# A change to a kernel

A Trainium2 kernel in raw Bass for eight cores. Each change is traced through the code before it is run; then its result is given, and at the end why.

## The inputs

From the reference program:

~~~python
kernel_name = 'mk_sandwich_d1_jaxref_1024_7984d3'
~~~

The reference program's inputs, by name, type and shape, before any split over the cores:

~~~text
L0_attn_hidden_state: float32 [32, 2048, 1024]
L0_attn_Wq: float32 [1024, 1024]
L0_attn_bq: float32 [1024]
L0_attn_Wk: float32 [1024, 1024]
L0_attn_bk: float32 [1024]
L0_attn_Wv: float32 [1024, 1024]
L0_attn_bv: float32 [1024]
L0_attn_Wo: float32 [1024, 1024]
L0_attn_bo: float32 [1024]
L0_ffn_W_r: float32 [1024, 1024]
L0_ffn_W_k: float32 [1024, 1024]
L0_ffn_W_v: float32 [1024, 1024]
L0_ffn_mu_r: float32 [1024]
L0_ffn_mu_k: float32 [1024]
~~~

## The kernel

This version passes the check below. Parts that the changes do not touch are left out, as marked.

~~~python
import numpy as np
import ml_dtypes
import concourse.bass as bass
import concourse.mybir as mybir
from concourse.bass_utils import run_bass_kernel_spmd
from contextlib import ExitStack
F32 = mybir.dt.float32
BF16 = mybir.dt.bfloat16
FP16 = mybir.dt.float16
AF = mybir.ActivationFunctionType
ALU = mybir.AluOpType
D = 1024
S = 2048
BS = 512
NB = S // BS
NSEQ = 4
NIT = NSEQ * NB
EPS = 1e-5
PITCH = 528
PAIRS = [0, 4, 1, 5, 2, 6, 3, 7]
WNAMES = ["wv", "wq", "wk", "wo", "wr", "wk2", "wv2"]
NCH = 5
CH = 2048
def slots_of(it):
    return [0, 1, 2, 4] if it % NB == 0 else [0, 1, 2, 3, 4]
def has(b):
    return 0 <= b < NIT
def build_core():
    nc = bass.Bass("TRN2", target_bir_lowering=False, dynamic_dma_scratch_size=1024)
    st = ExitStack()
    xin = nc.dram_tensor("x", [NSEQ * S, D], F32, kind="ExternalInput").ap()
    out = nc.dram_tensor("out", [NSEQ * S, D], F32, kind="ExternalOutput").ap()
    wdram = {n: nc.dram_tensor(n, [128, 8 * D], F32, kind="ExternalInput").ap() for n in WNAMES}
    cst_d = nc.dram_tensor("cst", [128, 40], F32, kind="ExternalInput").ap()
    bo_d = nc.dram_tensor("bo", [1, D], F32, kind="ExternalInput").ap()
    cos_d = nc.dram_tensor("cosd", [4, 128, S], F32, kind="ExternalInput").ap()
    sin_d = nc.dram_tensor("sind", [4, 128, S], F32, kind="ExternalInput").ap()
    tri_d = nc.dram_tensor("trid", [128, 256], BF16, kind="ExternalInput").ap()
    wbf = {n: nc.dram_tensor(n + "_bf", [128, 8 * D], BF16).ap() for n in ("wv", "wq", "wk", "wr", "wk2")}
    sb = lambda name, shape, dtype: st.enter_context(nc.sbuf_tensor(name, shape, dtype))
    ring = sb("ring", [128, NCH * CH], BF16)
    res = sb("res", [128, 8 * CH], BF16)
    qT = sb("qT", [128, 8 * BS], BF16)
    kT = [sb("kT%d" % i, [128, 8 * BS], BF16) for i in range(2)]
    vx = [sb("vx%d" % i, [128, 4 * 1040], BF16) for i in range(2)]
    P = [sb("P%d" % i, [128, 5120], BF16) for i in range(2)]
    aT = sb("aT", [128, 8 * BS], BF16)
    h2T = sb("h2T", [128, 8 * PITCH], BF16)
# ... lines 49 to 61 left out
    sinb = [sb("sinb%d" % i, [128, BS], F32)[:, :] for i in range(2)] + [P[1][:, 8 * BS:10 * BS].bitcast(F32)]
    um = [oa[i // 2][:, BS * (i % 2):BS * (i % 2 + 1)] for i in range(4)]
    bob = sb("bob", [128, D], F32)
    tri = sb("tri", [128, 256], BF16)
    cst = sb("csts", [128, 40], F32)
    bqs, bks, bvs, murs, muks = [cst[:, 8 * i:8 * i + 8] for i in range(5)]
    bvb = sb("bvb", [128, 8], BF16)
    small = sb("small", [128, 16 + 2 + 8 + 16 * 16], F32)
    omr, omk, neg4, mhalf = small[:, 0:8], small[:, 8:16], small[:, 16:17], small[:, 17:18]
    rc = [small[:, 18 + 4 * i:22 + 4 * i] for i in range(2)]
    lns = {}
    for k in range(4):
        for i in range(4):
            o = 26 + 16 * (4 * k + i)
            lns["xwyf"[k], i] = (small[:, o:o + 12], small[:, o + 12:o + 14], small[:, o + 14:o + 15],
                                 small[:, o + 15:o + 16])
    ps = lambda name, cols: st.enter_context(nc.psum_tensor(name, [128, cols], F32))
    sS = [ps("sA", 2 * BS), ps("sB", 2 * BS)]
    av = [ps("av0", BS), ps("av1", BS)]
    pj = [ps("pj0", BS), ps("pj1", BS)]
    sem = lambda name: st.enter_context(nc.semaphore(name))
    m_v, m_qk, m_sc, m_av = sem("m_v"), sem("m_qk"), sem("m_sc"), sem("m_av")
    m_r, m_k, m_f, m_wo, m_bf = sem("m_r"), sem("m_k"), sem("m_f"), sem("m_wo"), sem("m_bf")
    v_init, v_cst, v_bob = sem("v_init"), sem("v_cst"), sem("v_bob")
    v_rope, v_mask, v_rc, v_ao = sem("v_rope"), sem("v_mask"), sem("v_rc"), sem("v_ao")
    v_ka, v_fe, v_out, v_we = sem("v_ka"), sem("v_fe"), sem("v_out"), sem("v_we")
    v_hx, v_mix = sem("v_hx"), sem("v_mix")
    v_st = {k: sem("v_st_" + k) for k in "xwyf"}
    v_mv = {k: sem("v_mv_" + k) for k in "xwyf"}
    a_cast, a_v, a_exp, a_tanh, a_rel = sem("a_cast"), sem("a_v"), sem("a_exp"), sem("a_tanh"), sem("a_rel")
    a_on, a_hy, a_fn = sem("a_on"), sem("a_hy"), sem("a_fn")
    g_ve = {k: sem("g_ve_" + k) for k in "xwyf"}
    g_rs = {k: sem("g_rs_" + k) for k in "xwyf"}
    g_nm = {k: sem("g_nm_" + k) for k in "wyf"}
    g_rope, g_y, g_u, g_col, g_cast = sem("g_rope"), sem("g_y"), sem("g_u"), sem("g_col"), sem("g_cast")
    two = lambda name: [sem("%s%d" % (name, i)) for i in range(2)]
    d_cst, d_tri, d_bob = sem("d_cst"), sem("d_tri"), sem("d_bob")
    d_ring = [sem("d_ring%d" % i) for i in range(NCH)]
    d_stg = [sem("d_stg%d" % i) for i in range(6)]
    d_lat = [sem("d_lat%d" % i) for i in range(3)]
    d_wst, d_wlt = sem("d_wst"), two("d_wlt")
    d_x, d_x0, d_hf, d_hx, d_ax = two("d_x"), two("d_x0"), two("d_hf"), two("d_hx"), two("d_ax")
    d_cs = [sem("d_cs%d" % i) for i in range(3)]
    d_yo = two("d_yo")
    def view(t, off, dims):
        full = t[:, :]
        return bass.AP(full.tensor, off, [[full.shape[1], 128]] + dims)
    SC0 = [8 * sum(len(slots_of(i)) for i in range(it)) for it in range(NIT + 1)]
    def n_qk(it, p, wi, half):
        return 16 * it + 4 * p + 2 * wi + half + 1
    def n_rope(it, p, wi, half, q2):
        return 32 * it + 8 * p + 4 * wi + 2 * half + q2 + 1
    def n_ropeg(it, p, wi, q2):
        return 16 * it + 4 * p + 2 * wi + q2 + 1
    def n_sc(it, r, k):
        return SC0[it] + len(slots_of(it)) * r + k + 1
    def n_av(it, r, hd):
        return 16 * it + 2 * r + hd + 1
    def n_wo(it, j):
        return 8 * it + j + 1
    def n_mix(b, m):
        return 16 * b + m + 1
    def n_t(b, j):
        return 4 * b + j + 1
    def n_8(b, c):
        return 8 * b + c + 1
    def n_x(b, j, residual):
        if residual:
            before = 1 + 4 * b + (2 if b + 1 < NIT else 0)
        else:
            before = 0 if b == 0 else 1 + 4 * (b - 1)
        return 16 * (before + j // 2 + 1)
    def n_two(b, j):
        return 16 * (2 * b + j // 2 + 1)
    CS = [0, 1, 2, 0]
    def n_cs(b, p):
        return 32 * (2 * b + (2 if p == 3 else 1)) if CS[p] == 0 else 32 * (b + 1)
    NAMES = ["r%d" % i for i in range(8)] + ["v3"] + ["%s%d" % (w, p) for p in range(4) for w in "qk"]
    POINT = {n: i for i, n in enumerate(NAMES)}
    def at(it, name):
        return len(NAMES) * it + POINT[name]
    FIRST = [("wv", c) for c in range(4)] + [(n, c) for c in range(4) for n in ("wq", "wk")]
    LATE = [(n, c) for n in ("wo", "wk2", "wr", "wv2") for c in range(4)]
    uses, given, load_at = [], [], []
    def use(name, b, c, point):
        if has(b) and not (b == 0 and name in ("wq", "wk")):
            i = len(uses)
            first = at(0, "r0")
            if i > 0:
                first = max(first, load_at[i - 1])
            if i >= NCH:
                first = max(first, given[i - NCH])
            if b == 0 and (name, c) in LATE:
                first = max(first, at(0, "r%d" % (LATE.index((name, c)) // 2)))
            uses.append((name, b, c))
            given.append(point)
            load_at.append(first)
    for it in range(-1, NIT + 1):
# ... lines 160 to 162 left out
            use("wk2", it - 1, c, at(it, "r1" if c < 2 else "r2"))
        for c in range(4):
            use("wr", it - 1, c, at(it, "r3" if c < 2 else "r7"))
        for c in (0, 1):
            use("wv", it + 1, c, at(it, "v3"))
        for p in range(4):
            use("wq", it + 1, p, at(it, "q%d" % p))
            use("wk", it + 1, p, at(it, "k%d" % p))
    place = {u: i for i, u in enumerate(uses)}
    def chunk(name, b, c):
        if name in ("wo", "wv2"):
            return res, CH * (c + (4 if name == "wv2" else 0))
        if b == 0 and name in ("wq", "wk"):
            return res, CH * (2 * c + (1 if name == "wk" else 0))
        return ring, CH * (place[name, b, c] % NCH)
    def given_by(i):
        n, b, c = uses[i]
        if n == "wv":
            return m_v, n_8(b, 3 if c < 2 else 7)
        if n in ("wq", "wk"):
            return m_qk, n_qk(b, c, 0 if n == "wq" else 1, 1)
        if n == "wr":
            return m_r, n_8(b, 3 if c < 2 else 7)
        return m_k, n_8(b, 2 * c + 1)
    def stage(t):
        return t[:, 0:2 * CH].bitcast(F32)
    STAGE = [yb[:, 0:2 * D], yb[:, 2 * D:4 * D], stage(kact), stage(xr), stage(xk), stage(aT)]
    LSTAGE = [stage(xr), stage(xk), stage(tr)]
    def first_place(i):
        return ring[:, CH * i:CH * (i + 1)] if i < 4 else res[:, CH * (i - 4):CH * (i - 3)]
    def late_place(j):
        if j < 4:
            return res[:, CH * j:CH * (j + 1)]
        if j >= 12:
            return res[:, CH * (j - 8):CH * (j - 7)]
        return kact[:, CH * (j % 2):CH * (j % 2 + 1)]
    def load_weights(e, point):
        for i in range(4, len(uses)):
            if load_at[i] != point:
                continue
            n, b, c = uses[i]
            if b == 0 and (n, c) in LATE:
                j = LATE.index((n, c))
                e.wait_ge(d_wlt[j % 2], 16 * (j // 2 - 1))
            elif b == 1:
                e.wait_ge(d_wst, 16 * 12)
            dm = e.dma_start(out=ring[:, CH * (i % NCH):CH * (i % NCH + 1)], in_=wbf[n][:, CH * c:CH * (c + 1)])
            if i >= NCH:
                s, v = given_by(i - NCH)
                dm._wait_ge(s, v)
            dm.then_inc(d_ring[i % NCH], 16)
    def program_sync(e):
        def load_first(i):
            n, c = FIRST[i]
            dm = e.dma_start(out=STAGE[i % 6], in_=wdram[n][:, CH * c:CH * (c + 1)])
            if i >= 6:
                dm._wait_ge(a_cast, i - 5)
            dm.then_inc(d_stg[i % 6], 16)
        def store_first(i):
            n, c = FIRST[i]
            e.dma_start(out=wbf[n][:, CH * c:CH * (c + 1)], in_=first_place(i))._wait_ge(a_cast, i + 1).then_inc(d_wst, 16)
        def load_late(j):
            n, c = LATE[j]
            dm = e.dma_start(out=LSTAGE[j % 3], in_=wdram[n][:, CH * c:CH * (c + 1)])
            if j < 3:
                dm._wait_ge(a_cast, 12)
            else:
                dm._wait_ge(g_cast, j - 2)
            dm.then_inc(d_lat[j % 3], 16)
        def store_late(j):
            n, c = LATE[j]
            if 4 <= j < 12:
                e.dma_start(out=wbf[n][:, CH * c:CH * (c + 1)], in_=late_place(j))._wait_ge(
                    g_cast, j + 1).then_inc(d_wlt[j % 2], 16)
        def load_x(b, j, residual):
            sl = j % 2
            src = xin[BS * b + 128 * j:BS * b + 128 * (j + 1), :]
            if b == 0 and j >= 2 and not residual:
                e.dma_start(out=oa[sl][:, :], in_=src).then_inc(d_x0[sl], 16)
                return
            dm = e.dma_start(out=xs[sl][:, :], in_=src)
            if residual:
                if j >= 2:
                    dm._wait_ge(g_y, n_t(b, j - 2))
                elif has(b + 1):
                    dm._wait_ge(v_hx, n_t(b + 1, j + 2))
                else:
                    dm._wait_ge(g_y, n_t(b - 1, j + 2))
            elif j >= 2:
                dm._wait_ge(v_hx, n_t(b, j - 2))
            elif b == 1:
                dm._wait_ge(v_hx, n_t(0, j))
            elif b > 1:
                dm._wait_ge(g_y, n_t(b - 2, j + 2))
            dm.then_inc(d_x[sl], 16)
        def load_cs(b, p):
            if not has(b):
                return
            sl, n = CS[p], b % NB
            if p == 3:
                e.wait_ge(v_rope, n_rope(b, 0, 1, 1, 1))
            elif b > 0:
                if p == 2:
                    e.wait_ge(m_av, n_av(b - 1, 7, 1))
                else:
                    e.wait_ge(v_rope, n_rope(b - 1, 3 if p == 0 else 1, 1, 1, 1))
            e.dma_start(out=cosb[sl], in_=cos_d[p, :, n * BS:(n + 1) * BS]).then_inc(d_cs[sl], 16)
            e.dma_start(out=sinb[sl], in_=sin_d[p, :, n * BS:(n + 1) * BS]).then_inc(d_cs[sl], 16)
        def put_hfm(b, j):
            sl = j % 2
            if b > 0:
                e.wait_ge(m_v, n_8(b - 1, 7))
            e.dma_start_transpose(view(hfm, 128 * j, [[BS, 8], [1, 128]]), ht[sl][:, :])._wait_ge(
                v_hx, n_t(b, j)).then_inc(d_hf[sl], 16)
        def put_ao(it, r):
            if it > 0:
                e.wait_ge(m_wo, n_wo(it - 1, 7))
            e.dma_start_transpose(view(aT, BS * PAIRS[r], [[128, 4], [1, 128]]), ao[r % 2][:, :])._wait_ge(
                v_ao, n_av(it, r, 1)).then_inc(d_ax[r % 2], 16)
        def put_out(b, tj):
            e.dma_start(out=out[BS * b + 128 * tj:BS * b + 128 * (tj + 1), :], in_=y[tj])._wait_ge(
                v_out, n_t(b, tj)).then_inc(d_yo[tj % 2], 16)
        def put_h2(it, tj):
            sl = tj % 2
            if it > 0:
                e.wait_ge(g_col, it)
            e.dma_start_transpose(view(h2T, 16 + 128 * tj, [[PITCH, 8], [1, 128]]), ht[sl][:, :])._wait_ge(
                a_hy, n_t(it, tj)).then_inc(d_hx[sl], 16)
        e.dma_start(out=cst[:, :], in_=cst_d[:, :]).then_inc(d_cst, 16)
        for j in range(4):
# ... lines 293 to 313 left out
        load_x(1, 1, False)
        e.dma_start(out=bob[:, :], in_=bass.AP(bo_d.tensor, 0, [[0, 128], [1, D]])).then_inc(d_bob, 16)
        for j in range(3):
            load_late(j)
        for i in range(12):
            store_first(i)
        for it in range(NIT + 1):
            att, nxt, fin = has(it), has(it + 1), has(it - 1)
            for r in range(8):
                if r == 0 and it > 0 and nxt:
                    load_x(it + 1, 0, False)
                    load_x(it + 1, 1, False)
                if fin and r >= 6:
                    put_out(it - 1, r - 6)
                if nxt and 2 <= r <= 5:
                    put_hfm(it + 1, r - 2)
                    if r < 4:
                        load_x(it + 1, r, False)
                if att and r in (4, 5):
                    load_x(it, r - 4, True)
# ... lines 334 to 340 left out
                if att and r > 0:
                    put_ao(it, r - 1)
                load_weights(e, at(it, "r%d" % r))
            if att:
                put_ao(it, 7)
            load_cs(it + 1, 2)
            if fin:
                put_out(it - 1, 2)
                put_out(it - 1, 3)
            if att:
                load_x(it, 2, True)
                load_x(it, 3, True)
                put_h2(it, 0)
            load_cs(it + 1, 3)
            if att:
                for tj in range(1, 4):
                    put_h2(it, tj)
        for sl in range(2):
            e.wait_ge(d_yo[sl], n_two(NIT - 1, 3))
    def program_tensor(e):
        def need(name, b, c):
            if b == 0 and (name, c) in FIRST:
                e.wait_ge(a_cast, FIRST.index((name, c)) + 1)
            elif name == "wo":
                if b == 0:
                    e.wait_ge(g_cast, c + 1)
            elif name == "wv2":
                if b == 0:
                    e.wait_ge(g_cast, 12 + c + 1)
            else:
                i = place[name, b, c]
                e.wait_ge(d_ring[i % NCH], 16 * (i // NCH if i % NCH < 4 else i // NCH + 1))
        def v_first(it, g):
            if g == 0:
                need("wv", it, 0)
                need("wv", it, 1)
            e.wait_ge(d_hf[g % 2], n_two(it, g))
            if it > 0 and g % 2 == 0:
                e.wait_ge(a_exp, SC0[it])
# ... lines 380 to 416 left out
        def qk_step(it, p, wi):
            if has(it):
                qk_group(it, p, wi, 0)
                qk_group(it, p, wi, 1)
        def scores(it, r, k):
# ... lines 422 to 424 left out
            if k == 0:
                e.wait_ge(g_rope, n_ropeg(it, md % 4, 1, md // 4))
            if i < 2:
                e.wait_ge(v_rope, n_rope(it, 3, i, 1, 1))
# ... lines 429 to 461 left out
        def k_group(b, dk, part):
            if part == 0:
                if dk % 2 == 0:
                    need("wk2", b, dk // 2)
                if dk == 0:
                    e.wait_ge(v_mix, n_mix(b, 7))
                if dk >= 2:
                    e.wait_ge(a_rel, n_8(b, dk - 2))
# ... lines 470 to 480 left out
        def r_group(b, g, part):
            hh, tj = g // 4, g % 4
            if part == 0:
# ... lines 484 to 486 left out
                if g == 0:
                    e.wait_ge(v_mix, n_mix(b, 15))
                if g < 2:
                    e.wait_ge(a_rel, n_8(b, 6 + g))
# ... lines 491 to 542 left out
        def fold_group(hh):
            need("wo", 0, 2 * hh)
            need("wo", 0, 2 * hh + 1)
            e.wait_ge(v_cst, 3)
            e.wait_ge(a_v, n_8(0, 6 + hh))
            for md in range(8):
                t, w = chunk("wo", 0, 2 * hh + md // 4)
                w = w + BS * (md % 4)
                m = e.matmul(pj[hh][:, :], view(bvb, md, [[0, 128]]), t[:, w:w + BS], start=md == 0, stop=md == 7)
            m.then_inc(m_bf, 1)
# ... lines 553 to 557 left out
        for it in range(NIT + 1):
# ... lines 559 to 616 left out
    def program_vector(e):
        e.memset(mhalf, -0.5).then_inc(v_init, 1)
        e.memset(neg4, -4.0).then_inc(v_init, 1)
        e.memset(view(h2T, 15, [[PITCH, 8], [1, 1]]), 0.0).then_inc(v_init, 1)
        for b in range(2):
            e.memset(view(vx[b], 64, [[65, 64], [1, 1]]), 1.0).then_inc(v_init, 1)
        e.wait_ge(d_cst, 16)
        e.tensor_scalar(omr, murs, -1.0, 1.0, ALU.mult, ALU.add).then_inc(v_cst, 1)
        e.tensor_scalar(omk, muks, -1.0, 1.0, ALU.mult, ALU.add).then_inc(v_cst, 1)
        e.tensor_copy(bvb[:, :], bvs).then_inc(v_cst, 1)
        def stats(k, b, j, src):
            stt, mv, rs, nm = lns[k, j]
            e.bn_stats(stt[:, 0:6], src[:, 0:BS])
            e.bn_stats(stt[:, 6:12], src[:, BS:D]).then_inc(v_st[k], 1)
            e.bn_aggr(mv[:, :], stt[:, :])._wait_ge(v_st[k], n_t(b, j)).then_inc(v_mv[k], 1)
        def stats_x(b, j):
            if b == 0 and j >= 2:
                e.wait_ge(d_x0[j % 2], 16)
                stats("x", b, j, oa[j % 2])
            else:
                e.wait_ge(d_x[j % 2], n_x(b, j, False))
                stats("x", b, j, xs[j % 2])
        def stats_w(it, tj):
            e.wait_ge(v_we, n_wo(it, 4 + tj))
            stats("w", it, tj, y[tj])
        def stats_y(it, tj):
            e.wait_ge(g_y, n_t(it, tj))
            stats("y", it, tj, y[tj])
        def stats_f(b, tj):
            e.wait_ge(v_fe, n_8(b, 2 * tj + 1))
            stats("f", b, tj, oa[tj % 2])
        def norm_x(b, j):
            stt, mv, rs, nm = lns["x", j]
            src = oa[j % 2] if b == 0 and j >= 2 else xs[j % 2]
            if j >= 2:
                e.wait_ge(d_hf[j % 2], n_two(b, j - 2))
            elif b > 1:
                e.wait_ge(d_hx[j % 2], n_two(b - 2, j + 2))
            elif b == 1:
                e.wait_ge(d_hf[j % 2], n_two(0, j + 2))
            e.tensor_scalar(ht[j % 2][:, :], src[:, :], mv[:, 0:1], rs[:, :], ALU.subtract, ALU.mult)._wait_ge(
                g_rs["x"], n_t(b, j)).then_inc(v_hx, 1)
        def final(b, tj):
            e.tensor_tensor(y[tj], oa[tj % 2][:, :], y[tj], ALU.add)._wait_ge(a_fn, n_t(b, tj)).then_inc(v_out, 1)
        def rope(it, p, wi):
            if not has(it):
                return
            for half in range(2):
# ... lines 665 to 671 left out
                for q2 in range(2):
                    o = 2 * q2 + half
                    i = e.scalar_tensor_tensor(rsc[wi][:, BS * o:BS * (o + 1)], src, bias, tabs[q2], ALU.add, ALU.mult)
                    if half == 0 and (it > 0 or p > 0):
                        i._wait_ge(g_rope, n_ropeg(it, p, wi, q2) - 4)
                    i.then_inc(v_rope, 1)
        def mask(it, r, k):
# ... lines 679 to 690 left out
            else:
# ... lines 692 to 697 left out
                done = n_sc(it, r, ns - 1)
            e.tensor_tensor(a, a, m, ALU.mult)._wait_ge(a_exp, done).then_inc(v_mask, 1)
        def rc_wide(hd):
            return view(small, 18 + 4 * hd, [[1, 4], [0, 64]])
        def norm_av(it, r, hd):
            e.reciprocal(rc[hd].rearrange("p (a b) -> p a b", b=1), view(av[hd], 64, [[65, 4], [1, 1]]))._wait_ge(
                m_av, n_av(it, r, hd)).then_inc(v_rc, 1)
            if hd == 0 and (it > 0 or r >= 2):
                e.wait_ge(d_ax[r % 2], 16 * (4 * it + r // 2))
            e.tensor_tensor(view(ao[r % 2], 64 * hd, [[128, 4], [1, 64]]), view(av[hd], 0, [[65, 4], [1, 64]]),
                            rc_wide(hd), ALU.mult)._wait_ge(v_rc, n_av(it, r, hd)).then_inc(v_ao, 1)
        def square(b, dk):
            k = kact[:, BS * dk:BS * (dk + 1)]
            e.tensor_tensor(k, k, k, ALU.mult)._wait_ge(a_rel, n_8(b, dk)).then_inc(v_ka, 1)
        def gate(b, g):
            tj, hh, sl = g // 2, g % 2, (g // 2) % 2
            if hh == 0 and tj >= 2:
                e.wait_ge(v_out, n_t(b, tj - 2))
            e.wait_ge(a_tanh, n_8(b, 4 * hh + tj))
            e.scalar_tensor_tensor(oa[sl][:, BS * hh:BS * (hh + 1)], tr[:, D * tj + BS * hh:D * tj + BS * (hh + 1)], 1.0,
                                   pj[(tj + 1 + hh) % 2][:, :], ALU.add, ALU.mult)._wait_ge(
                m_f, n_8(b, g)).then_inc(v_fe, 1)
        def wo_bias(it, j):
            hh, tj = j // 4, j % 4
            if hh == 0:
                if it > 0:
                    e.wait_ge(d_yo[tj % 2], n_two(it - 1, tj))
                else:
                    e.wait_ge(a_cast, 12)
            if it == 0 and tj == 0:
                e.wait_ge(v_bob, hh + 1)
            e.tensor_tensor(y[tj][:, BS * hh:BS * (hh + 1)], pj[j % 2][:, :], bob[:, BS * hh:BS * (hh + 1)],
                            ALU.add)._wait_ge(m_wo, n_wo(it, j)).then_inc(v_we, 1)
        def mix(b, m):
            c, dst, mu = m % 8, (xk, xr)[m // 8], (muks, murs)[m // 8]
            if c == 0:
                if b > 0:
                    if m == 0:
                        e.wait_ge(m_k, n_8(b - 1, 7))
                    else:
                        e.wait_ge(m_r, n_8(b - 1, 7))
                else:
                    e.wait_ge(g_cast, 16)
            e.scalar_tensor_tensor(dst[:, BS * c:BS * (c + 1)], h2T[:, PITCH * c + 16:PITCH * c + 528], mu[:, c:c + 1],
                                   um[m % 4], ALU.mult, ALU.add)._wait_ge(g_u, n_mix(b, m)).then_inc(v_mix, 1)
        def fold(hh):
            if hh == 0:
                e.wait_ge(d_bob, 16)
            e.tensor_tensor(bob[:, BS * hh:BS * (hh + 1)], pj[hh][:, :], bob[:, BS * hh:BS * (hh + 1)], ALU.add)._wait_ge(
                m_bf, hh + 1).then_inc(v_bob, 1)
        for j in (0, 2):
# ... lines 749 to 755 left out
        for it in range(NIT + 1):
            att, nxt, fin = has(it), has(it + 1), has(it - 1)
            b = it - 1
            for r in range(8):
# ... lines 760 to 763 left out
                if fin:
# ... lines 765 to 769 left out
                    elif r == 2:
                        square(b, 3)
                        square(b, 4)
                        mix(b, 12)
                        square(b, 5)
                    elif r == 3:
                        square(b, 7)
                    else:
                        gate(b, 2 * r - 8)
                if nxt and 2 <= r <= 5:
                    norm_x(it + 1, r - 2)
                if att:
                    if r > 0:
                        norm_av(it, r - 1, 1)
                    mask(it, r, 1)
                if fin:
# ... lines 786 to 797 left out
                        mix(b, 14)
                        square(b, 6)
                        mix(b, 15)
                    elif r >= 4:
                        gate(b, 2 * r - 7)
                        stats_f(b, r - 4)
                        if r > 4:
                            final(b, r - 5)
                if nxt and 1 <= r <= 4:
                    stats_x(it + 1, r - 1)
            if att:
                norm_av(it, 7, 0)
                norm_av(it, 7, 1)
            if fin:
                final(b, 3)
            if it == 0:
                fold(0)
                fold(1)
            rope(it + 1, 0, 0)
            if att:
                for j in range(8):
# ... lines 819 to 834 left out
    def program_scalar(e):
        def cast(i):
            e.copy(first_place(i), STAGE[i % 6])._wait_ge(d_stg[i % 6], 16 * (i // 6 + 1)).then_inc(a_cast, 1)
        def v_copy(it, g):
            hh, tj = g // 4, g % 4
            if it == 0 and g == 0:
                e.wait_ge(v_init, 5)
            if it > 1 and g == 0:
                e.wait_ge(m_av, n_av(it - 1, 7, 1))
            src = sS[g // 2][:, BS * (g % 2):BS * (g % 2 + 1)] if hh == 0 else pj[g % 2][:, :]
            e.copy(view(vx[it % 2], 1040 * tj + 520 * hh, [[65, 8], [1, 64]]),
                   src.rearrange("p (a b) -> p a b", a=8))._wait_ge(m_v, n_8(it, g)).then_inc(a_v, 1)
        def exp(it, r, k):
            n, buf = it % NB, P[r % 2]
            sl = slots_of(it)
            s, i = sl[k], len(sl) * r + k
            qlo = 128 * (s + 1) if n == 0 and s < 3 else 0
            if k == 0 and r >= 2:
                e.wait_ge(m_av, n_av(it, r - 2, 1))
            elif k == 0:
                e.wait_ge(g_rope, n_ropeg(it, 3, r, 1))
            e.activation(out=view(buf, BS * s + qlo, [[2560, 2], [1, BS - qlo]]),
                         in_=view(sS[i % 2], qlo, [[BS, 2], [1, BS - qlo]]), func=AF.Exp, scale=0.125,
                         bias=neg4)._wait_ge(m_sc, n_sc(it, r, k)).then_inc(a_exp, 1)
        def tanh(b, g):
            hh, tj = g // 4, g % 4
            if g == 0:
                if b > 0:
                    e.wait_ge(v_fe, n_8(b - 1, 7))
                else:
                    e.wait_ge(g_cast, 16)
            bank = pj[g % 2] if g < 4 else pj[tj % 2]
            e.activation(out=tr[:, D * tj + BS * hh:D * tj + BS * (hh + 1)], in_=bank[:, :], func=AF.Tanh,
                         scale=0.5)._wait_ge(m_r, n_8(b, g)).then_inc(a_tanh, 1)
        def relu(b, dk):
            if dk == 0:
                if b > 0:
                    e.wait_ge(m_f, n_8(b - 1, 7))
                else:
                    e.wait_ge(d_wlt[0], 16 * 4)
                    e.wait_ge(d_wlt[1], 16 * 4)
            e.activation(out=kact[:, BS * dk:BS * (dk + 1)], in_=pj[dk % 2][:, :], func=AF.Relu)._wait_ge(
                m_k, n_8(b, dk)).then_inc(a_rel, 1)
        def norm_w(it, tj):
            stt, mv, rs, nm = lns["w", tj]
            e.activation(out=y[tj], in_=y[tj], func=AF.Identity, scale=rs[:, :], bias=nm[:, :])._wait_ge(
                g_nm["w"], n_t(it, tj)).then_inc(a_on, 1)
        def norm_y(it, tj):
            stt, mv, rs, nm = lns["y", tj]
            if tj >= 2:
                e.wait_ge(d_hx[tj % 2], n_two(it, tj - 2))
            elif has(it + 1):
                e.wait_ge(d_hf[tj % 2], n_two(it + 1, tj + 2))
            else:
                e.wait_ge(d_hx[tj % 2], n_two(it - 1, tj + 2))
            e.activation(out=ht[tj % 2][:, :], in_=y[tj], func=AF.Identity, scale=rs[:, :], bias=nm[:, :])._wait_ge(
                g_nm["y"], n_t(it, tj)).then_inc(a_hy, 1)
        def norm_f(b, tj):
            stt, mv, rs, nm = lns["f", tj]
            e.activation(out=oa[tj % 2][:, :], in_=oa[tj % 2][:, :], func=AF.Identity, scale=rs[:, :],
                         bias=nm[:, :])._wait_ge(g_nm["f"], n_t(b, tj)).then_inc(a_fn, 1)
        for i in range(4):
            cast(i)
        cast(4)
        for g in range(4):
            v_copy(0, g)
            cast(5 + g)
        for i in range(9, 12):
            cast(i)
        for it in range(NIT + 1):
            att, nxt, fin = has(it), has(it + 1), has(it - 1)
            b = it - 1
            def evict(r, i):
                if r == 0:
                    if att:
                        v_copy(it, 4 + i)
                elif fin:
                    if r < 3:
                        relu(b, 4 * r - 4 + i)
                    elif r == 3:
                        tanh(b, i)
                    elif i == 0:
                        tanh(b, r)
            for r in range(8):
                ns = len(slots_of(it))
                if att:
                    exp(it, r, 0)
                    exp(it, r, 1)
                evict(r, 0)
                if att:
                    exp(it, r, 2)
                if fin and r > 4:
                    norm_f(b, r - 5)
                if att and ns == 5:
                    exp(it, r, 3)
                evict(r, 1)
                if att:
                    exp(it, r, ns - 1)
                evict(r, 2)
                evict(r, 3)
            for g in range(4):
                if nxt:
                    v_copy(it + 1, g)
                if g == 1 and fin:
                    norm_f(b, 3)
            load_weights(e, at(it, "v3"))
            if att:
                norm_w(it, 0)
                norm_w(it, 1)
            load_weights(e, at(it, "q0"))
            if att:
                norm_w(it, 2)
                norm_w(it, 3)
                norm_y(it, 0)
            load_weights(e, at(it, "k0"))
            if att:
                norm_y(it, 1)
            load_weights(e, at(it, "q1"))
            if att:
                norm_y(it, 2)
            load_weights(e, at(it, "k1"))
            if att:
                norm_y(it, 3)
            for p in (2, 3):
                load_weights(e, at(it, "q%d" % p))
                load_weights(e, at(it, "k%d" % p))
    def program_gpsimd(e):
        e.wait_ge(v_init, 3)
        def cast_late(j):
            if j == 0:
                e.wait_ge(a_cast, 12)
                e.wait_ge(m_qk, n_qk(0, 3, 1, 1))
                e.wait_ge(d_wst, 16 * 12)
            if 6 <= j < 12:
                e.wait_ge(d_wlt[j % 2], 16 * (j // 2 - 2))
            e.tensor_copy(late_place(j), LSTAGE[j % 3])._wait_ge(d_lat[j % 3], 16 * (j // 3 + 1)).then_inc(g_cast, 1)
        def rstd(k, b, j, eps):
            stt, mv, rs, nm = lns[k, j]
            e.tensor_scalar(mv[:, 1:2], mv[:, 1:2], eps, None, ALU.add)._wait_ge(v_mv[k], n_t(b, j)).then_inc(g_ve[k], 1)
            e.tensor_tensor(rs[:, :], mv[:, 1:2], mhalf, ALU.pow)._wait_ge(g_ve[k], n_t(b, j)).then_inc(g_rs[k], 1)
            if k != "x":
                e.tensor_scalar(nm[:, :], mv[:, 0:1], rs[:, :], -1.0, ALU.mult, ALU.mult)._wait_ge(
                    g_rs[k], n_t(b, j)).then_inc(g_nm[k], 1)
        def rope_sum(it, p, wi):
            if not has(it):
                return
            dst = qT if wi == 0 else kT[it % 2]
            if it > 0 and p == 0 and wi == 0:
                e.wait_ge(m_sc, SC0[it])
            for q2 in range(2):
                md = p + 4 * q2
                e.tensor_tensor(dst[:, BS * md:BS * (md + 1)], rsc[wi][:, BS * 2 * q2:BS * (2 * q2 + 1)],
                                rsc[wi][:, BS * (2 * q2 + 1):BS * (2 * q2 + 2)],
                                ALU.subtract if q2 == 0 else ALU.add)._wait_ge(
                    v_rope, n_rope(it, p, wi, 1, q2)).then_inc(g_rope, 1)
        def add_x(it, tj):
            e.wait_ge(d_x[tj % 2], n_x(it, tj, True))
            e.tensor_tensor(y[tj], y[tj], xs[tj % 2][:, :], ALU.add)._wait_ge(a_on, n_t(it, tj)).then_inc(g_y, 1)
        def older(b, m):
            c, om = m % 8, (omk, omr)[m // 8]
            if m == 0:
                e.wait_ge(d_hx[0], n_two(b, 2))
                e.wait_ge(d_hx[1], n_two(b, 3))
                e.wait_ge(v_cst, 3)
                if b > 0:
                    e.wait_ge(v_out, n_t(b - 1, 3))
            i = e.tensor_scalar(um[m % 4], h2T[:, PITCH * c + 15:PITCH * c + 527], om[:, c:c + 1], None, ALU.mult)
            if m >= 4:
                i._wait_ge(v_mix, n_mix(b, m) - 4)
            i.then_inc(g_u, 1)
        def carry(b):
            e.wait_ge(v_mix, n_mix(b, 15))
            new = view(h2T, 15, [[PITCH, 8], [1, 1]])
            if b % NB == NB - 1:
                e.memset(new, 0.0).then_inc(g_col, 1)
            else:
                e.tensor_copy(new, view(h2T, 527, [[PITCH, 8], [1, 1]])).then_inc(g_col, 1)
        for j in range(4):
            rstd("x", 0, j, EPS)
        for p in range(4):
            rope_sum(0, p, 0)
            rope_sum(0, p, 1)
        for it in range(NIT + 1):
            att, nxt, fin = has(it), has(it + 1), has(it - 1)
            b = it - 1
            for r in range(8):
                if fin and r == 0:
                    for m in range(4, 8):
                        older(b, m)
                if fin and r == 1:
                    for m in range(8, 12):
                        older(b, m)
                if nxt and 2 <= r <= 5:
                    rstd("x", it + 1, r - 2, EPS)
                if fin and r == 2:
                    for m in range(12, 16):
                        older(b, m)
                    carry(b)
                if it == 0:
                    cast_late(2 * r)
                    cast_late(2 * r + 1)
                if fin and r > 4:
                    rstd("f", b, r - 5, 4 * EPS)
            if fin:
                rstd("f", b, 3, 4 * EPS)
            rope_sum(it + 1, 0, 0)
            if att:
                rstd("w", it, 0, EPS)
                rstd("w", it, 1, EPS)
                add_x(it, 0)
                rstd("w", it, 2, EPS)
                add_x(it, 1)
                rstd("w", it, 3, EPS)
                add_x(it, 2)
            rope_sum(it + 1, 0, 1)
            if att:
                rstd("y", it, 0, EPS)
                add_x(it, 3)
                rstd("y", it, 1, EPS)
            rope_sum(it + 1, 1, 0)
            if att:
                rstd("y", it, 2, EPS)
            rope_sum(it + 1, 1, 1)
            if att:
                rstd("y", it, 3, EPS)
            rope_sum(it + 1, 2, 0)
            rope_sum(it + 1, 2, 1)
            rope_sum(it + 1, 3, 0)
            if att:
                for m in range(4):
                    older(it, m)
            rope_sum(it + 1, 3, 1)
    with nc.allow_low_precision(reason="bf16 matmul operands"):
        with nc.Block() as block:
            @block.sync
            def _(eng):
                program_sync(eng)
            @block.tensor
            def _(eng):
                program_tensor(eng)
            @block.vector
            def _(eng):
                program_vector(eng)
            @block.scalar
            def _(eng):
                program_scalar(eng)
            @block.gpsimd
            def _(eng):
                program_gpsimd(eng)
    st.close()
    return nc
def make_consts():
    half = D // 2
    j = np.arange(half, dtype=np.float64)
    inv = 1.0 / (10000.0 ** (j / half))
    t = np.arange(S, dtype=np.float64)
    ang = t[None, :] * inv[:, None]
    cos = np.cos(ang).astype(np.float32).reshape(4, 128, S)
    sin = np.sin(ang).astype(np.float32).reshape(4, 128, S)
    ii = np.arange(128)
    tri0 = np.where(ii[:, None] >= ii[None, :], 1.0, 0.0)
    tri4 = np.where(ii[:, None] <= ii[None, :], 1.0, 0.0)
    return cos, sin, np.concatenate([tri0, tri4], axis=1).astype(ml_dtypes.bfloat16)
# ... lines 1098 to 1113 left out
def kernel(L0_attn_hidden_state, L0_attn_Wq, L0_attn_bq, L0_attn_Wk, L0_attn_bk,
           L0_attn_Wv, L0_attn_bv, L0_attn_Wo, L0_attn_bo,
           L0_ffn_W_r, L0_ffn_W_k, L0_ffn_W_v, L0_ffn_mu_r, L0_ffn_mu_k):
    x = np.asarray(L0_attn_hidden_state)
    weights = (L0_attn_Wq, L0_attn_bq, L0_attn_Wk, L0_attn_bk, L0_attn_Wv, L0_attn_bv,
               L0_attn_Wo, L0_attn_bo, L0_ffn_W_r, L0_ffn_W_k, L0_ffn_W_v,
               L0_ffn_mu_r, L0_ffn_mu_k)
    nc = build_core()
    in_maps = [make_inmap(x[4 * i:4 * (i + 1)], weights) for i in range(8)]
    res = run_bass_kernel_spmd(nc, in_maps, core_ids=list(range(8)))
    outs = [np.asarray(r["out"]).reshape(NSEQ, S, D) for r in res.results]
    return np.concatenate(outs, axis=0)
~~~

## The check

Each version is built for the chip and then run in the instruction-level simulator with its race detector on. The run must end, and the outputs must be finite and agree with the reference within bounds. A version can fail by a data race, a semaphore race, a deadlock, NaN or inf, wrong values, a read of memory that it has not written, or a refusal by the build. The simulator fills memory that was never written with NaN and refuses most reads of bytes that still belong to an earlier tile.

## Change 1, to the kernel above

~~~diff
--- before.py
+++ after.py
@@ -37,6 +37,9 @@
     sin_d = nc.dram_tensor("sind", [4, 128, S], F32, kind="ExternalInput").ap()
     tri_d = nc.dram_tensor("trid", [128, 256], BF16, kind="ExternalInput").ap()
     wbf = {n: nc.dram_tensor(n + "_bf", [128, 8 * D], BF16).ap() for n in ("wv", "wq", "wk", "wr", "wk2")}
+    def view(t, off, dims):
+        full = t[:, :]
+        return bass.AP(full.tensor, off, [[full.shape[1], 128]] + dims)
     sb = lambda name, shape, dtype: st.enter_context(nc.sbuf_tensor(name, shape, dtype))
     ring = sb("ring", [128, NCH * CH], BF16)
     res = sb("res", [128, 8 * CH], BF16)
@@ -66,15 +69,18 @@
     cst = sb("csts", [128, 40], F32)
     bqs, bks, bvs, murs, muks = [cst[:, 8 * i:8 * i + 8] for i in range(5)]
     bvb = sb("bvb", [128, 8], BF16)
-    small = sb("small", [128, 16 + 2 + 8 + 16 * 16], F32)
+    small = sb("small", [128, 16 + 2 + 8 + 16 * 16 + 1], F32)
     omr, omk, neg4, mhalf = small[:, 0:8], small[:, 8:16], small[:, 16:17], small[:, 17:18]
+    mhalf2 = view(small, 17, [[0, 2]])
     rc = [small[:, 18 + 4 * i:22 + 4 * i] for i in range(2)]
-    lns = {}
+    lns, lnp = {}, {}
     for k in range(4):
+        o = 26 + 64 * k
         for i in range(4):
-            o = 26 + 16 * (4 * k + i)
-            lns["xwyf"[k], i] = (small[:, o:o + 12], small[:, o + 12:o + 14], small[:, o + 14:o + 15],
-                                 small[:, o + 15:o + 16])
+            lns["xwyf"[k], i] = (small[:, o + 12 * i:o + 12 * i + 12], small[:, o + 48 + 2 * i:o + 50 + 2 * i],
+                                 small[:, o + 56 + i:o + 57 + i], small[:, o + 60 + i:o + 61 + i])
+        for i in range(2):
+            lnp["xwyf"[k], i] = (view(small, o + 49 + 4 * i, [[2, 2]]), small[:, o + 56 + 2 * i:o + 58 + 2 * i])
     ps = lambda name, cols: st.enter_context(nc.psum_tensor(name, [128, cols], F32))
     sS = [ps("sA", 2 * BS), ps("sB", 2 * BS)]
     av = [ps("av0", BS), ps("av1", BS)]
@@ -89,11 +95,11 @@
     v_st = {k: sem("v_st_" + k) for k in "xwyf"}
     v_mv = {k: sem("v_mv_" + k) for k in "xwyf"}
     a_cast, a_v, a_exp, a_tanh, a_rel = sem("a_cast"), sem("a_v"), sem("a_exp"), sem("a_tanh"), sem("a_rel")
-    a_on, a_hy, a_fn = sem("a_on"), sem("a_hy"), sem("a_fn")
+    a_on, a_hy, a_fn, a_u = sem("a_on"), sem("a_hy"), sem("a_fn"), sem("a_u")
     g_ve = {k: sem("g_ve_" + k) for k in "xwyf"}
     g_rs = {k: sem("g_rs_" + k) for k in "xwyf"}
     g_nm = {k: sem("g_nm_" + k) for k in "wyf"}
-    g_rope, g_y, g_u, g_col, g_cast = sem("g_rope"), sem("g_y"), sem("g_u"), sem("g_col"), sem("g_cast")
+    g_rope, g_y, g_col, g_cast = sem("g_rope"), sem("g_y"), sem("g_col"), sem("g_cast")
     two = lambda name: [sem("%s%d" % (name, i)) for i in range(2)]
     d_cst, d_tri, d_bob = sem("d_cst"), sem("d_tri"), sem("d_bob")
     d_ring = [sem("d_ring%d" % i) for i in range(NCH)]
@@ -103,9 +109,6 @@
     d_x, d_x0, d_hf, d_hx, d_ax = two("d_x"), two("d_x0"), two("d_hf"), two("d_hx"), two("d_ax")
     d_cs = [sem("d_cs%d" % i) for i in range(3)]
     d_yo = two("d_yo")
-    def view(t, off, dims):
-        full = t[:, :]
-        return bass.AP(full.tensor, off, [[full.shape[1], 128]] + dims)
     SC0 = [8 * sum(len(slots_of(i)) for i in range(it)) for it in range(NIT + 1)]
     def n_qk(it, p, wi, half):
         return 16 * it + 4 * p + 2 * wi + half + 1
@@ -119,6 +122,8 @@
         return 16 * it + 2 * r + hd + 1
     def n_wo(it, j):
         return 8 * it + j + 1
+    def n_p(b, j):
+        return 2 * b + j // 2 + 1
     def n_mix(b, m):
         return 16 * b + m + 1
     def n_t(b, j):
@@ -166,8 +171,8 @@
         for c in (0, 1):
             use("wv", it + 1, c, at(it, "v3"))
         for p in range(4):
-            use("wq", it + 1, p, at(it, "q%d" % p))
-            use("wk", it + 1, p, at(it, "k%d" % p))
+            use("wq", it + 1, p, at(it, "q%d" % p) if p < 3 else at(it + 1, "r0"))
+            use("wk", it + 1, p, at(it, "k%d" % p) if p < 3 else at(it + 1, "r0"))
     place = {u: i for i, u in enumerate(uses)}
     def chunk(name, b, c):
         if name in ("wo", "wv2"):
@@ -323,8 +328,8 @@
                 if r == 0 and it > 0 and nxt:
                     load_x(it + 1, 0, False)
                     load_x(it + 1, 1, False)
-                if fin and r >= 6:
-                    put_out(it - 1, r - 6)
+                if fin and r == 7:
+                    put_out(it - 1, 0)
                 if nxt and 2 <= r <= 5:
                     put_hfm(it + 1, r - 2)
                     if r < 4:
@@ -345,15 +350,14 @@
                 put_ao(it, 7)
             load_cs(it + 1, 2)
             if fin:
-                put_out(it - 1, 2)
-                put_out(it - 1, 3)
+                for tj in range(1, 4):
+                    put_out(it - 1, tj)
             if att:
                 load_x(it, 2, True)
                 load_x(it, 3, True)
-                put_h2(it, 0)
             load_cs(it + 1, 3)
             if att:
-                for tj in range(1, 4):
+                for tj in range(4):
                     put_h2(it, tj)
         for sl in range(2):
             e.wait_ge(d_yo[sl], n_two(NIT - 1, 3))
@@ -739,7 +743,7 @@
                 else:
                     e.wait_ge(g_cast, 16)
             e.scalar_tensor_tensor(dst[:, BS * c:BS * (c + 1)], h2T[:, PITCH * c + 16:PITCH * c + 528], mu[:, c:c + 1],
-                                   um[m % 4], ALU.mult, ALU.add)._wait_ge(g_u, n_mix(b, m)).then_inc(v_mix, 1)
+                                   um[m % 4], ALU.mult, ALU.add)._wait_ge(a_u, n_mix(b, m)).then_inc(v_mix, 1)
         def fold(hh):
             if hh == 0:
                 e.wait_ge(d_bob, 16)
@@ -775,6 +779,8 @@
                     elif r == 3:
                         square(b, 7)
                     else:
+                        if r >= 6:
+                            final(b, r - 6)
                         gate(b, 2 * r - 8)
                 if nxt and 2 <= r <= 5:
                     norm_x(it + 1, r - 2)
@@ -801,14 +807,13 @@
                     elif r >= 4:
                         gate(b, 2 * r - 7)
                         stats_f(b, r - 4)
-                        if r > 4:
-                            final(b, r - 5)
                 if nxt and 1 <= r <= 4:
                     stats_x(it + 1, r - 1)
             if att:
                 norm_av(it, 7, 0)
                 norm_av(it, 7, 1)
             if fin:
+                final(b, 2)
                 final(b, 3)
             if it == 0:
                 fold(0)
@@ -878,7 +883,7 @@
         def norm_w(it, tj):
             stt, mv, rs, nm = lns["w", tj]
             e.activation(out=y[tj], in_=y[tj], func=AF.Identity, scale=rs[:, :], bias=nm[:, :])._wait_ge(
-                g_nm["w"], n_t(it, tj)).then_inc(a_on, 1)
+                g_nm["w"], n_p(it, tj)).then_inc(a_on, 1)
         def norm_y(it, tj):
             stt, mv, rs, nm = lns["y", tj]
             if tj >= 2:
@@ -888,11 +893,25 @@
             else:
                 e.wait_ge(d_hx[tj % 2], n_two(it - 1, tj + 2))
             e.activation(out=ht[tj % 2][:, :], in_=y[tj], func=AF.Identity, scale=rs[:, :], bias=nm[:, :])._wait_ge(
-                g_nm["y"], n_t(it, tj)).then_inc(a_hy, 1)
+                g_nm["y"], n_p(it, tj)).then_inc(a_hy, 1)
         def norm_f(b, tj):
             stt, mv, rs, nm = lns["f", tj]
             e.activation(out=oa[tj % 2][:, :], in_=oa[tj % 2][:, :], func=AF.Identity, scale=rs[:, :],
                          bias=nm[:, :])._wait_ge(g_nm["f"], n_t(b, tj)).then_inc(a_fn, 1)
+        def older(b, m):
+            c, om = m % 8, (omk, omr)[m // 8]
+            if m == 0:
+                e.wait_ge(d_hx[0], n_two(b, 2))
+                e.wait_ge(d_hx[1], n_two(b, 3))
+                e.wait_ge(v_cst, 3)
+                if b > 0:
+                    e.wait_ge(g_col, b)
+                    e.wait_ge(v_out, n_t(b - 1, 3))
+            i = e.activation(out=um[m % 4], in_=h2T[:, PITCH * c + 15:PITCH * c + 527], func=AF.Identity,
+                             scale=om[:, c:c + 1])
+            if m >= 4:
+                i._wait_ge(v_mix, n_mix(b, m) - 4)
+            i.then_inc(a_u, 1)
         for i in range(4):
             cast(i)
         cast(4)
@@ -923,15 +942,26 @@
                 evict(r, 0)
                 if att:
                     exp(it, r, 2)
-                if fin and r > 4:
-                    norm_f(b, r - 5)
+                if fin and r == 0:
+                    older(b, 4)
                 if att and ns == 5:
                     exp(it, r, 3)
                 evict(r, 1)
+                if fin and r < 3:
+                    older(b, (5, 8, 12)[r])
                 if att:
                     exp(it, r, ns - 1)
                 evict(r, 2)
+                if fin and r < 3:
+                    older(b, (6, 9, 13)[r])
                 evict(r, 3)
+                if fin and r == 0:
+                    older(b, 7)
+                elif fin and r < 3:
+                    older(b, (10, 14)[r - 1])
+                    older(b, (11, 15)[r - 1])
+                if fin and r > 4:
+                    norm_f(b, r - 5)
             for g in range(4):
                 if nxt:
                     v_copy(it + 1, g)
@@ -946,18 +976,18 @@
                 norm_w(it, 2)
                 norm_w(it, 3)
                 norm_y(it, 0)
+                norm_y(it, 1)
             load_weights(e, at(it, "k0"))
-            if att:
-                norm_y(it, 1)
             load_weights(e, at(it, "q1"))
             if att:
                 norm_y(it, 2)
+                norm_y(it, 3)
             load_weights(e, at(it, "k1"))
-            if att:
-                norm_y(it, 3)
-            for p in (2, 3):
-                load_weights(e, at(it, "q%d" % p))
-                load_weights(e, at(it, "k%d" % p))
+            load_weights(e, at(it, "q2"))
+            if att:
+                for m in range(4):
+                    older(it, m)
+            load_weights(e, at(it, "k2"))
     def program_gpsimd(e):
         e.wait_ge(v_init, 3)
         def cast_late(j):
@@ -975,6 +1005,15 @@
             if k != "x":
                 e.tensor_scalar(nm[:, :], mv[:, 0:1], rs[:, :], -1.0, ALU.mult, ALU.mult)._wait_ge(
                     g_rs[k], n_t(b, j)).then_inc(g_nm[k], 1)
+        def rstd_pair(k, b, i):
+            var, rs = lnp[k, i]
+            n = n_p(b, 2 * i)
+            e.tensor_scalar(var, var, EPS, None, ALU.add)._wait_ge(v_mv[k], n_t(b, 2 * i + 1)).then_inc(g_ve[k], 1)
+            e.tensor_tensor(rs, var, mhalf2, ALU.pow)._wait_ge(g_ve[k], n).then_inc(g_rs[k], 1)
+            for t in range(2):
+                stt, mv, r1, n1 = lns[k, 2 * i + t]
+                o = e.tensor_scalar(n1[:, :], mv[:, 0:1], r1[:, :], -1.0, ALU.mult, ALU.mult)._wait_ge(g_rs[k], n)
+            o.then_inc(g_nm[k], 1)
         def rope_sum(it, p, wi):
             if not has(it):
                 return
@@ -990,18 +1029,6 @@
         def add_x(it, tj):
             e.wait_ge(d_x[tj % 2], n_x(it, tj, True))
             e.tensor_tensor(y[tj], y[tj], xs[tj % 2][:, :], ALU.add)._wait_ge(a_on, n_t(it, tj)).then_inc(g_y, 1)
-        def older(b, m):
-            c, om = m % 8, (omk, omr)[m // 8]
-            if m == 0:
-                e.wait_ge(d_hx[0], n_two(b, 2))
-                e.wait_ge(d_hx[1], n_two(b, 3))
-                e.wait_ge(v_cst, 3)
-                if b > 0:
-                    e.wait_ge(v_out, n_t(b - 1, 3))
-            i = e.tensor_scalar(um[m % 4], h2T[:, PITCH * c + 15:PITCH * c + 527], om[:, c:c + 1], None, ALU.mult)
-            if m >= 4:
-                i._wait_ge(v_mix, n_mix(b, m) - 4)
-            i.then_inc(g_u, 1)
         def carry(b):
             e.wait_ge(v_mix, n_mix(b, 15))
             new = view(h2T, 15, [[PITCH, 8], [1, 1]])
@@ -1018,17 +1045,9 @@
             att, nxt, fin = has(it), has(it + 1), has(it - 1)
             b = it - 1
             for r in range(8):
-                if fin and r == 0:
-                    for m in range(4, 8):
-                        older(b, m)
-                if fin and r == 1:
-                    for m in range(8, 12):
-                        older(b, m)
                 if nxt and 2 <= r <= 5:
                     rstd("x", it + 1, r - 2, EPS)
-                if fin and r == 2:
-                    for m in range(12, 16):
-                        older(b, m)
+                if fin and r == 3:
                     carry(b)
                 if it == 0:
                     cast_late(2 * r)
@@ -1039,31 +1058,19 @@
                 rstd("f", b, 3, 4 * EPS)
             rope_sum(it + 1, 0, 0)
             if att:
-                rstd("w", it, 0, EPS)
-                rstd("w", it, 1, EPS)
+                rstd_pair("w", it, 0)
                 add_x(it, 0)
-                rstd("w", it, 2, EPS)
+                rstd_pair("w", it, 1)
                 add_x(it, 1)
-                rstd("w", it, 3, EPS)
                 add_x(it, 2)
+                rstd_pair("y", it, 0)
+                add_x(it, 3)
             rope_sum(it + 1, 0, 1)
             if att:
-                rstd("y", it, 0, EPS)
-                add_x(it, 3)
-                rstd("y", it, 1, EPS)
-            rope_sum(it + 1, 1, 0)
-            if att:
-                rstd("y", it, 2, EPS)
-            rope_sum(it + 1, 1, 1)
-            if att:
-                rstd("y", it, 3, EPS)
-            rope_sum(it + 1, 2, 0)
-            rope_sum(it + 1, 2, 1)
-            rope_sum(it + 1, 3, 0)
-            if att:
-                for m in range(4):
-                    older(it, m)
-            rope_sum(it + 1, 3, 1)
+                rstd_pair("y", it, 1)
+            for p in range(1, 4):
+                rope_sum(it + 1, p, 0)
+                rope_sum(it + 1, p, 1)
     with nc.allow_low_precision(reason="bf16 matmul operands"):
         with nc.Block() as block:
             @block.sync
~~~

### Trace

1. Hunks in order.
- `view` moves above the SBUF allocations.
- `small` becomes 283 columns; `mhalf2`, `lnp` and a new `lns` layout appear.
- `g_u` goes and `a_u` comes, so the semaphore count is unchanged. `n_p` is added.
- The `wq`/`wk` p=3 release point becomes `at(it+1,"r0")`.
- Sync: `put_out(0)` at r=7, 1..3 in the tail, `put_h2(0)` after `load_cs(it+1,3)`.
- Vector: `mix` waits on `a_u`; `final` moves to the starts of r=6 and r=7, then the tail.
- Scalar: `norm_w`/`norm_y` wait on `n_p`; `older` moves here from gpsimd; `norm_f` moves to the end of r; the q3/k3 loads go.
- Gpsimd: `rstd_pair` for w and y, `carry` at r=3, a new tail order.

2. Layout of `small`. The blocks start at o=26, 90, 154 and 218. Inside a block, stt takes +0..47, mv +48..55, rs +56..59 and nm +60..63. The last column is 281 of 283, and `rc` ends at 25. `lnp` for i=0 is columns +49 and +51, the variances of tiles 0 and 1; i=1 gives +53 and +55. Its rs covers +56..57 or +58..59, which equals `r1` of the two tiles. `mhalf2` repeats column 17 with step 0, inside the row. It needs the value -0.5 from `v_init`, and gpsimd begins with `wait_ge(v_init, 3)`. Shapes are [128,2] throughout, and every operand is in SBUF, which GpSimd can reach.

3. Are the counts in `rstd_pair` right? `g_ve`, `g_rs` and `g_nm` each rise once per pair, giving 2b+i+1; `n_p(0,0)=1`, `n_p(0,3)=2`, `n_p(15,3)=32`. The first instruction waits `v_mv[k] >= n_t(b, 2*i+1)`, so both `bn_aggr` results exist. x and f keep `rstd` and `n_t`. Only the second nm instruction increments. Can the first still be unfinished? Both run on the same partitions. The Trainium skill's GPSIMD page says each core takes the next instruction after finishing its share, and completion requires all eight cores. The count therefore covers both writes.

4. `older` on scalar. It reads `om`, covered by `wait_ge(v_cst, 3)`. It reads h2T columns 15..526: the transposes are covered by both `d_hx` waits, and column 15 by `wait_ge(g_col, b)`. For b=0 column 15 is the vector memset, third of `v_init`, and scalar waited for 5 in `v_copy(0,0)`. um overlays `oa`: `v_out` for b-1, tile 3 covers the last `final`, and m>=4 waits on mix m-4. The activation has a pointer scale and the default bias, forms already used separately by `norm_w` and `tanh`. It emits m=0..3 in the tail, 4..7 at r=0, 8..11 at r=1 and 12..15 at r=2, in rising order. `a_u` reaches `n_mix(b,m)` exactly. At it=16 `att` is false, yet the `fin` calls still run, so block 15 is complete.

5. Can older and mix block each other? older(b,8) needs mix 4 of r=0, and older(b,12) needs mix 8 of r=1. At r=2 vector runs square 3, square 4, mix 12, square 5; scalar runs relu 4, relu 5, older 12, relu 6, older 13. Mix 12 waits on something that follows only relu 5. relu 7 and older 14, 15 then feed mix 14 and 15. The exps between them wait on `m_sc` and earlier `m_av`, not on these mixes. The printed part shows no cycle; the mixes at r=0 and r=1 are partly left out.

6. `carry(b)` at r=3 waits for mix 15, which follows all reads of column 15. The x `rstd` of r=2 and r=3 precede it, so `norm_x` is not held behind it there. `put_h2(it)` still waits `g_col >= it`.

7. `final` and `oa`. final(b,0) at r=6 precedes gate 4, which waits `v_out >= n_t(b,0)`; final(b,1) at r=7 precedes gate 6. The inputs are norm_f(b,0) at the end of scalar r=5 and norm_f(b,1) at the end of r=6. stats_f(b,0) runs on vector at r=4 and its rstd at gpsimd r=5, so no path leads back to r=6. finals 2 and 3 come after the loop, with norm_f 3 in the `g == 1` slot. `put_out(0)` at r=7 and 1..3 later follow the same order, and `wo_bias` still waits on `d_yo` before overwriting y.

8. Sync tail: `load_cs(it+1,3)` waits on vector rope (0,1), and put_h2(0) is now behind it. norm_y(2) needs that put_h2, while rope (0,1) does not need norm_y(2). The residual loads precede both, waiting on add_x 0 and 1. That closes acyclically.

9. Weights. With wq3 and wk3 released at r0, their slots go to uses five later, issued by sync, whose loop visits r0. Every load point derives from `given` or an r point, so none remains at q3 or k3. wq3 loads at k0 and wk3 at q1, both before their matmuls. Load q2 precedes older 0..3 and waits on qk (2,0), which needs no mix.

10. Gpsimd tail against vector. Pair y0 now precedes rope_sum(0,1), so vector must reach stats_y 0 and 1 before rope (1,1), which waits that sum through `n_ropeg - 4`. Pair y1 precedes rope_sum(1,0), so stats_y 2 and 3 must come before rope (2,0). The earlier order also allowed later places. The vector tail (the lines after `for j in range(8):`) is left out, so this stays open. On scalar, norm_y 0,1 before load k0 needs norm_w 0..3, the adds, vector's stats_y 0 and 1, pair y0 and an earlier transpose each, none of which needs load k0, so that side is acyclic.

11. Weighing. Buffers, counts and operands hold. The riskiest new access is scalar's read of h2T column 15, closed by `e.wait_ge(g_col, b)`. The remaining doubt is the unseen vector order of step 10, where an unfavourable placement would hang. The forecast is a pass, with deadlock as the next possibility.

Verdict before the run: it passes the check (chance of passing: 77 in 100).

### Result

The version failed with a semaphore race.

~~~text
SemaphoreRace: DVE (I-17643) waits for semaphore $187 d_yo0 >= 16, which can be met by SP (I-213) (incremented it to 16) and also by SP (I-224) (incremented it to 32): on hardware the wait may pass after either.
~~~

## Trying a fix

The vector engine's wait for `d_yo0` >= 16 is `wo_bias(1, 0)`, with `n_two(0, 0)` = 16. It counts SP's `put_out(0, 0)`, the step to 16; `put_out(0, 2)` is the step to 32. The latter waits only for `v_out`, from a `final` ahead of the wait, so it is ordered neither after the wait nor after the first store's completion. Before the change `put_out(0, 0)` stood at r=6, ahead of `put_ao(1, 5)`, whose completion `norm_av(1, 7, 0)` awaits before `put_ao(1, 7)` may go; that likely gave the order. `if fin and r == 7:` moves the store behind `put_ao(1, 5)`. Stores 1 and 3 on `d_yo1`, now both in the tail, have the same slip. Making the second store of each semaphore wait for the first's full count inside `put_out` mends both and keeps the new placement.

~~~diff
--- before.py
+++ after.py
@@ -286,4 +286,6 @@
                 v_ao, n_av(it, r, 1)).then_inc(d_ax[r % 2], 16)
         def put_out(b, tj):
+            if tj >= 2:
+                e.wait_ge(d_yo[tj % 2], n_two(b, tj - 2))
             e.dma_start(out=out[BS * b + 128 * tj:BS * b + 128 * (tj + 1), :], in_=y[tj])._wait_ge(
                 v_out, n_t(b, tj)).then_inc(d_yo[tj % 2], 16)
~~~

SP issues stores 2 and 3 only after stores 0 and 1 have completed, so their increments follow the ones that `wo_bias` counts. The next block's store 0 or 1 follows `final`, which follows the `wo_bias` waits of that block, so the added waits are themselves unambiguous. They need only stores already issued by SP, so they add no cycle. What remains is a second fault that the first one hid, in the moved tails or in `rstd_pair`. Chance of passing: 82 in 100.

The patched version passed the check.

The run confirms that the added wait in `put_out` removes the report with the new store placement kept; the patched version was not run on a chip. It cures the fault for both parities, though the `d_yo1` pair was never reported. The overlap of stores 0 and 2, and of 1 and 3, is given up, and the rest of SP's tail waits with them. By the same argument the wait could stand in vector's `final` for tiles 2 and 3; that was not run.

## Why change 1 failed

The deciding rule is the Trainium skill's DMA page: completion increments come per engine, so two DMAs in flight on one semaphore can fill a count of 16 together. Before the change no printed `d_yo` wait held the second store back until the first had completed. Distance between the two issues orders nothing; the order likely came from vector's wait for the completion of `put_ao(1, 5)`, issued after store 0 and awaited before store 2 could go. That is inferred: some lines of SP's loop are left out, and no run tested it.

On a chip, `wo_bias` could overwrite `y[1]` while it is still being stored: possible harm, not run.

The trace in hindsight. Step 7 fell short at "`wo_bias` still waits on `d_yo` before overwriting y". The words are true, but the step took the wait as enough without counting who raises the semaphore. Step 1 had listed the moved `put_out` calls, yet no later step compared the interval between stores sharing a parity, neither 0 and 2 nor 1 and 3.

Step 11's "Buffers, counts and operands hold" was false as well, since the count of 16 on `d_yo0` did not identify the store of `y[0]`. Step 11 also called the remaining doubt a deadlock in the hidden vector tail; the message reports no such thing, and the patched version keeps that order and passed. Step 10's open question is thereby settled for the simulator only. The recounts of the `lns` columns, `n_p`, and the q3/k3 load points hold.

To carry over. When a change moves DMA issues, list every DMA that increments each affected semaphore and check that none of the later ones can be in flight beside an earlier one when a wait for the earlier count runs. A wait for 16 identifies a store if no second store can add to that semaphore before the first has completed or the wait has passed.
